# A change to a kernel

A Trainium2 kernel in Tile for eight cores. Each change is traced through the code before it is run; then its result is given, and at the end why.

## The inputs

From the reference program:

~~~python
kernel_name = 'mk_flamingo_gated_d1_seqx_r8_3b777a'
~~~

The reference program's inputs, by name, type and shape, before any split over the cores:

~~~text
x: bfloat16 [4, 256, 128]
ctx_2048: bfloat16 [4, 256, 256]
mask_BxS2_fk1: bfloat16 [4, 256]
g_xattn: bfloat16 [1]
g_ffn: bfloat16 [1]
L0_xattn_W_src: bfloat16 [256, 256]
L0_xattn_b_src: bfloat16 [256]
L0_xattn_W_tgt: bfloat16 [128, 128]
L0_xattn_b_tgt: bfloat16 [128]
L0_xattn_W_out: bfloat16 [128, 256]
L0_xattn_b_out: bfloat16 [128]
L0_ffn_router_w: bfloat16 [128, 8]
L0_ffn_router_b: bfloat16 [8]
L0_ffn_w1: bfloat16 [8, 128, 1024]
L0_ffn_b1: bfloat16 [8, 1024]
L0_ffn_w2: bfloat16 [8, 512, 128]
L0_ffn_b2: bfloat16 [8, 128]
~~~

## The kernel

This version passes the check below.

~~~python
from concourse import bass, mybir
BF = mybir.dt.bfloat16
F32 = mybir.dt.float32
I32 = mybir.dt.int32
U32 = mybir.dt.uint32
ALU = mybir.AluOpType
ACT = mybir.ActivationFunctionType
AX = mybir.AxisListType
def input_shard_spec():
    b = ("core_a", "core_b")
    return {
        "x": (b, "hbm", None),
        "ctx_2048": (b, None, None),
        "mask_BxS2_fk1": (b, None),
    }
def kernel(tc, ins, outs):
    nc = tc.nc
    out = outs[0]
    x, ctx, mask = ins["x"], ins["ctx_2048"], ins["mask_BxS2_fk1"]
    g_x, g_f = ins["g_xattn"], ins["g_ffn"]
    W_src, b_src = ins["L0_xattn_W_src"], ins["L0_xattn_b_src"]
    W_tgt, b_tgt = ins["L0_xattn_W_tgt"], ins["L0_xattn_b_tgt"]
    W_out, b_out = ins["L0_xattn_W_out"], ins["L0_xattn_b_out"]
    r_w, r_b = ins["L0_ffn_router_w"], ins["L0_ffn_router_b"]
    w1, b1 = ins["L0_ffn_w1"], ins["L0_ffn_b1"]
    w2, b2 = ins["L0_ffn_w2"], ins["L0_ffn_b2"]
    P = 128
    V, S, G, T = nc.vector, nc.scalar, nc.gpsimd, nc.tensor
    with tc.sbuf_pool(name="sb", bufs=1) as sb, tc.psum_pool(name="ps", bufs=7) as psp, tc.psum_pool(name="psw", bufs=1) as pswp, tc.manual_schedule():
        def bank(dt=F32):
            n = 512 if dt == F32 else 1024
            return psp.tile([P, n], dt, name="bank_bf" if dt == BF else "bank", tag="bank")
        def st(shape, dt, name):
            return sb.tile(shape, dt, name=name)
        def mm(out, lhsT, rhs, start, stop):
            T.matmul(out, lhsT=lhsT, rhs=rhs, start=start, stop=stop, skip_group_check=True)
        x_sb = st([P, P], BF, "x_sb")
        ctx_sb = st([P, 2, 256], BF, "ctx_sb")
        wsrc_sb = st([P, 2, 256], BF, "wsrc_sb")
        wtgt_sb = st([P, P], BF, "wtgt_sb")
        wout_sb = st([P, 256], BF, "wout_sb")
        mbc = st([P, 256], BF, "mbc")
        tmbc = st([P, P], BF, "tmbc")
        gg = st([P, 2], BF, "gg")
        bsrc = st([1, 256], BF, "bsrc")
        btgt = st([1, P], BF, "btgt")
        bout = st([1, P], BF, "bout")
        rb = st([P, 8], BF, "rb")
        rw = st([P, 8], BF, "rw")
        b1_sb = st([8, 1024], BF, "b1_sb")
        b2_sb = st([8, P], BF, "b2_sb")
        w1_sb = st([P, 8, 1024], BF, "w1_sb")
        w2_sb = st([P, 4, 8, P], BF, "w2_sb")
        ones = st([P, 512], BF, "ones")
        mones = st([P, P], BF, "mones")
        rones = st([P, P], BF, "rones")
        ident = st([P, P], BF, "ident")
        ident2 = st([P, P, 2], BF, "ident2")
        dsel = st([P, 8, P], BF, "dsel")
        pm = st([P, 2], F32, "pm")
        pmi = st([P, 2], I32, "pmi")
        iota8 = st([P, 8], F32, "iota8")
        epst = st([P, 1], F32, "epst")
        mone1 = st([P, 2], F32, "mone1")
        vaug = st([P, 2, 8, 17], BF, "vaug")
        nc.scalar.preload_act_table_set("natural_log_exp_and_others")
        nc.sync.dma_start(out=x_sb[:], in_=x[0, :, :])
        nc.scalar.dma_start(out=ctx_sb[:], in_=ctx[0, :, :].rearrange("(c p) f -> p c f", p=P))
        nc.sync.dma_start(out=wsrc_sb[:], in_=W_src[:, :].rearrange("(c p) f -> p c f", p=P))
        nc.scalar.dma_start(out=wtgt_sb[:], in_=W_tgt[:, :])
        pid = nc.sync.partition_id()
        nc.scalar.dma_start(out=wout_sb[:], in_=W_out[:, :])
        nc.sync.dma_start(out=tmbc[:], in_=mask[0, bass.ds((pid % 2) * P, P)].partition_broadcast(P))
        nc.sync.dma_start(out=gg[:, 0:1], in_=g_x[:].partition_broadcast(P))
        nc.sync.dma_start(out=gg[:, 1:2], in_=g_f[:].partition_broadcast(P))
        for e in range(0, 8, 2):
            nc.sync.dma_start(out=w1_sb[:, e : e + 2, :], in_=w1[e : e + 2, :, :].rearrange("e d f -> d e f"))
        for c in range(4):
            nc.sync.dma_start(out=w2_sb[:, c, :, :], in_=w2[:, c * P : (c + 1) * P, :].rearrange("e p d -> p e d"))
        G.dma_start(out=mbc[:], in_=mask[0, :].partition_broadcast(P))
        G.memset(ident[:], 1.0)
        G.affine_select(out=ident[:], in_=ident[:], pattern=[[-1, P]], compare_op=ALU.is_equal, fill=0.0, base=0, channel_multiplier=1)
        G.iota(pmi[:], pattern=[[0, 2]], base=0, channel_multiplier=1)
        G.dma_start(out=btgt[:], in_=b_tgt[:].unsqueeze(0))
        G.dma_start(out=bsrc[:], in_=b_src[:].unsqueeze(0))
        G.dma_start(out=bout[:], in_=b_out[:].unsqueeze(0))
        G.dma_start(out=rw[:], in_=r_w[:, :])
        G.dma_start(out=rb[:], in_=r_b[:].partition_broadcast(P))
        G.dma_start(out=b1_sb[:], in_=b1[:, :])
        G.dma_start(out=b2_sb[:], in_=b2[:, :])
        G.tensor_copy(ident2[:], ident[:].unsqueeze(2).to_broadcast([P, P, 2]))
        V.memset(ones[:], 1.0)
        V.memset(epst[:], 1e-5)
        V.memset(mone1[:], -1.0)
        V.memset(mones[:], -1.0)
        V.memset(rones[:], 1.0 / P)
        V.memset(vaug[:, :, :, 16:17], 1.0)
        V.tensor_scalar(out=pmi[:], in0=pmi[:], scalar1=16, scalar2=None, op0=ALU.bitwise_and)
        V.tensor_scalar(out=pm[:, 1:2], in0=pmi[:, 1:2], scalar1=1.0 / 64.0, scalar2=None, op0=ALU.mult)
        V.tensor_scalar(out=pm[:, 0:1], in0=pm[:, 1:2], scalar1=-1.0, scalar2=0.25, op0=ALU.mult, op1=ALU.add)
        warm = pswp.tile([P, 512], F32, name="warm")
        def fill(k, n=256):
            for _ in range(k):
                mm(warm[:, 0:n], ones[:, 0:P], ones[:, 0:n], True, True)
        def rstd_of(mv, nm):
            ln = st([P, 1], F32, nm + "_ln")
            rs = st([P, 1], F32, nm + "_rs")
            S.activation(ln[:], mv[:, 1:2], ACT.Ln, bias=epst[:])
            S.activation(rs[:], ln[:], ACT.Exp, scale=-0.5)
            return rs
        ctxT = st([P, 2, 256], BF, "ctxT")
        wkT = st([P, 2, P], BF, "wkT")
        wvT = st([P, 2, P], BF, "wvT")
        wqT = st([P, P], BF, "wqT")
        woT = st([P, 2, P], BF, "woT")
        xnT = st([P, P], BF, "xnT")
        mb = st([P, 256], BF, "mb")
        tmx = st([P, 2, P], BF, "tmx")
        kT = st([P, 256], BF, "kT")
        qx = st([P, 2, P], BF, "qx")
        xn = st([P, P], BF, "xn")
        bs1 = st([P, 6], F32, "bs1")
        mv1 = st([P, 2], F32, "mv1")
        fill(5, 512)
        V.bn_stats(bs1[:], x_sb[:])
        V.bn_aggr(mv1[:], bs1[:])
        rs1 = rstd_of(mv1, "ln1")
        ptA = bank(BF)
        for fc in range(2):
            for c in range(2):
                T.transpose(ptA[:, fc * 256 + c * P : fc * 256 + (c + 1) * P], ctx_sb[:, c, fc * P : (fc + 1) * P], ident[:])
        S.copy(ctxT[:, 0, :], ptA[:, 0:256])
        ptB = bank(BF)
        for fc in range(2):
            T.transpose(ptB[:, fc * P : (fc + 1) * P], wsrc_sb[:, 0, fc * P : (fc + 1) * P], ident[:])
        S.copy(wkT[:].rearrange("p a b -> p (a b)"), ptB[:, 0:256])
        T.transpose(ptB[:, 256 : 256 + P], wtgt_sb[:], ident[:])
        S.copy(wqT[:], ptB[:, 256 : 256 + P])
        V.tensor_scalar(out=xn[:], in0=x_sb[:], scalar1=mv1[:, 0:1], scalar2=rs1[:], op0=ALU.subtract, op1=ALU.mult)
        V.tensor_copy(ctxT[:, 1, :], ptA[:, 256:512])
        T.transpose(ptB[:, 256 + P : 512], xn[:], ident[:])
        V.tensor_copy(xnT[:], ptB[:, 256 + P : 512])
        V.tensor_scalar(out=mb[:], in0=mbc[:], scalar1=0.0, scalar2=-1e30, op0=ALU.is_equal, op1=ALU.mult)
        for i in range(2):
            V.tensor_scalar(out=tmx[:, i, :], in0=tmbc[:], scalar1=pm[:, i : i + 1], scalar2=None, op0=ALU.mult)
        pkq = bank()
        pk, pq = pkq[:, 0:256], pkq[:, 256 : 256 + P]
        mm(pq, btgt[:], ones[0:1, 0:P], True, False)
        mm(pk, bsrc[:, 0:P], ones[0:1, 0:256], False, False)
        for fc in range(2):
            mm(pk, wkT[:, fc, :], ctxT[:, fc, :], False, fc == 1)
        mm(pq, wqT[:], xnT[:], False, True)
        V.tensor_tensor(out=kT[:], in0=pk, in1=mbc[:], op=ALU.mult)
        V.tensor_tensor(out=qx[:], in0=pq.unsqueeze(1).to_broadcast([P, 2, P]), in1=tmx[:], op=ALU.mult)
        mx = st([P, 8], BF, "mx")
        R = st([P, 4, P, 2], BF, "R")
        at = st([P, 4, 2, 2, P], BF, "at")
        v1s = []
        for j in range(4):
            ps1 = bank()
            v1s.append(ps1[:].rearrange("p (i s) -> p i s", i=2))
            mm(v1s[j], ones[32 * j : 32 * j + 1, 0:P], mb[32 * j : 32 * j + 1, :].unsqueeze(1).to_broadcast([1, 2, 256]), True, False)
        for j in range(4):
            qd = slice(32 * j, 32 * j + 32)
            for i in range(2):
                mm(v1s[j][:, i, :], qx[qd, i, :], kT[qd, :], False, True)
        eg = st([P, 2], F32, "eg")
        tg = st([P, 2], F32, "tg")
        tgh = st([P, 1], F32, "tgh")
        G.tensor_scalar(out=eg[:], in0=gg[:], scalar1=40.0, scalar2=2.0, op0=ALU.min, op1=ALU.mult)
        S.activation(eg[:], eg[:], ACT.Exp)
        G.tensor_scalar(out=eg[:], in0=eg[:], scalar1=1.0, scalar2=None, op0=ALU.add)
        G.tensor_tensor(out=tg[:], in0=eg[:], in1=mone1[:], op=ALU.pow)
        G.tensor_scalar(out=tg[:], in0=tg[:], scalar1=-2.0, scalar2=1.0, op0=ALU.mult, op1=ALU.add)
        def make_R(j):
            (V if j >= 2 else G).tensor_tensor(
                out=R[:, j, :, :], in0=ident2[:], in1=mx[:, 2 * j : 2 * j + 2].unsqueeze(1).to_broadcast([P, P, 2]), op=ALU.mult
            )
        for j in range(4):
            V.tensor_reduce(out=mx[:, 2 * j : 2 * j + 2], in_=v1s[j], axis=AX.X, op=ALU.max)
            make_R(j)
        G.iota(iota8[:], pattern=[[1, 8]], base=0, channel_multiplier=0, allow_small_or_imprecise_dtypes=True)
        G.tensor_scalar(out=tgh[:], in0=tg[:, 1:2], scalar1=0.5, scalar2=None, op0=ALU.mult)
        G.iota(dsel[:], pattern=[[1, 8], [0, P]], base=0, channel_multiplier=0, allow_small_or_imprecise_dtypes=True)
        G.affine_select(out=dsel[:], in_=dsel[:], pattern=[[0, 8], [-1, P]], compare_op=ALU.is_equal, fill=-1.0, base=0, channel_multiplier=1)
        ptC = bank(BF)
        for fc in range(2):
            T.transpose(ptC[:, fc * P : (fc + 1) * P], wsrc_sb[:, 1, fc * P : (fc + 1) * P], ident[:])
        S.copy(wvT[:].rearrange("p a b -> p (a b)"), ptC[:, 0:256])
        for fc in range(2):
            T.transpose(ptC[:, 256 + fc * P : 256 + (fc + 1) * P], wout_sb[:, fc * P : (fc + 1) * P], ident[:])
        pv = bank()
        for c in range(2):
            mm(pv[:, 256 + c : 257 + c], mbc[0:1, c * P : (c + 1) * P], ones[0:1, 0:1], c == 0, True)
        mm(pv[:, 264:272], rones[:], rw[:], False, True)
        for c in range(2):
            mm(pv[:, c * P : (c + 1) * P], ones[0:1, 0:P], bsrc[:, P:256], False, False)
        mcol = st([P, 2], F32, "mcol")
        S.copy(mcol[:], pv[:, 256:258])
        fill(1, 512)
        for c in range(2):
            for fc in range(2):
                mm(pv[:, c * P : (c + 1) * P], ctxT[:, fc, c * P : (c + 1) * P], wvT[:, fc, :], False, fc == 1)
        for c in range(2):
            S.activation(vaug[:, c, :, 0:16], pv[:, c * P : (c + 1) * P].rearrange("p (h d) -> p h d", d=16), ACT.Copy, scale=mcol[:, c : c + 1])
        S.activation(woT[:].rearrange("p a b -> p (a b)"), ptC[:, 256:512], ACT.Copy, scale=tg[:, 0:1])
        boutg = st([1, P], BF, "boutg")
        S.activation(boutg[:], bout[:], ACT.Copy, scale=tg[0:1, 0:1])
        rwc = st([P, 8], F32, "rwc")
        V.tensor_tensor(out=rwc[:], in0=rw[:], in1=pv[:, 264:272], op=ALU.subtract)
        def scoresT(j):
            qd = slice(32 * j, 32 * j + 32)
            ps2 = bank()
            v2 = ps2[:].rearrange("p (c n) -> p c n", c=2)
            for c in range(2):
                mm(v2[:, c, :], mb[32 * j : 32 * j + 1, c * P : (c + 1) * P], ones[32 * j : 32 * j + 1, 0:256], c == 0, False)
            for c in range(2):
                mm(v2[:, c, :], kT[qd, c * P : (c + 1) * P], qx[qd, :, :].rearrange("p i t -> p (i t)"), False, False)
            return ps2
        def sub_exp(j, ps2):
            v2 = ps2[:].rearrange("p (c n) -> p c n", c=2)
            for c in range(2):
                mm(v2[:, c, :].rearrange("p (i t) -> p i t", i=2), mones[:], R[:, j, :, :].rearrange("p t i -> p i t"), False, True)
            S.activation(at[:, j, :, :, :].rearrange("p c i t -> p (c i t)"), ps2[:], ACT.Exp)
        def attnv(j):
            for i in range(2):
                for c in range(2):
                    mm(av[:, 2 * j + i, :], at[:, j, c, i, :], vaug[:, c, 2 * j + i, :], j == 0 and i == 0 and c == 0, c == 1)
        p2 = [scoresT(0), scoresT(1)]
        fill(2)
        sub_exp(0, p2[0])
        p2.append(scoresT(2))
        sub_exp(1, p2[1])
        p2.append(scoresT(3))
        pav = bank()
        av = pav[:, 0:136].rearrange("p (h d) -> p h d", d=17)
        sub_exp(2, p2[2])
        attnv(0)
        sub_exp(3, p2[3])
        attnv(1)
        px2 = bank()
        px2T = bank()
        mm(px2T[:, 0:P], x_sb[:], ident[:], True, False)
        mm(px2T[:, 0:P], boutg[:], ones[0:1, 0:P], False, False)
        mm(px2T[:, 0:P], woT[:, 0, :], xnT[:], False, False)
        mm(px2[:, 0:P], ident[:], x_sb[:], True, False)
        mm(px2[:, 0:P], ones[0:1, 0:P], boutg[:], False, False)
        mm(px2[:, 0:P], xnT[:], woT[:, 0, :], False, False)
        attnv(2)
        fill(1)
        attnv(3)
        fill(4)
        rc = st([P, 8], F32, "rc")
        V.reciprocal(rc[:].unsqueeze(2), av[:, :, 16:17])
        upd = st([P, 8, 16], BF, "upd")
        V.tensor_tensor(out=upd[:], in0=av[:, :, 0:16], in1=rc[:].unsqueeze(2).to_broadcast([P, 8, 16]), op=ALU.mult)
        pu = bank(BF)
        T.transpose(pu[:, 0:P], upd[:].rearrange("p h d -> p (h d)"), ident[:])
        fill(2)
        updT = st([P, P], BF, "updT")
        V.tensor_copy(updT[:], pu[:, 0:P])
        mm(px2T[:, 0:P], woT[:, 1, :], updT[:], False, True)
        mm(px2[:, 0:P], updT[:], woT[:, 1, :], False, True)
        x2T = st([P, P], F32, "x2T")
        S.copy(x2T[:], px2T[:, 0:P])
        x2 = st([P, P], F32, "x2")
        S.copy(x2[:], px2[:, 0:P])
        bs2 = st([P, 6], F32, "bs2")
        mv2 = st([P, 2], F32, "mv2")
        V.bn_stats(bs2[:], px2[:, 0:P])
        V.bn_aggr(mv2[:], bs2[:])
        rs2 = rstd_of(mv2, "ln2")
        fill(4)
        pl = bank()
        mm(pl[:, 0:8], x2T[:], rwc[:], True, True)
        x2n = st([P, P], BF, "x2n")
        G.tensor_scalar(out=x2n[:], in0=x2[:], scalar1=mv2[:, 0:1], scalar2=rs2[:], op0=ALU.subtract, op1=ALU.mult)
        nc.scalar.preload_act_table_set("exp_and_others")
        lg = st([P, 8], F32, "lg")
        V.scalar_tensor_tensor(out=lg[:], in0=pl[:, 0:8], scalar=rs2[:], in1=rb[:], op0=ALU.mult, op1=ALU.add)
        m8 = st([P, 8], F32, "m8")
        i8 = st([P, 8], U32, "i8")
        V.max(m8[:], lg[:])
        V.max_index(i8[:], m8[:], lg[:])
        D = st([P, 8, P], BF, "D")
        for q in range(2):
            V.tensor_scalar(out=D[:, 4 * q : 4 * q + 4, :], in0=dsel[:, 4 * q : 4 * q + 4, :], scalar1=i8[:, 0:1], scalar2=None, op0=ALU.is_equal)
        ohb = st([P, 8], BF, "ohb")
        V.tensor_scalar(out=ohb[:], in0=iota8[:], scalar1=i8[:, 0:1], scalar2=None, op0=ALU.is_equal)
        fill(8)
        xm = st([P, 8, P], BF, "xm")
        for q in range(2):
            pm_ = bank()
            mm(pm_[:], x2n[:], D[:, 4 * q : 4 * q + 4, :].rearrange("p e t -> p (e t)"), True, True)
            for r in range(2):
                e0 = 4 * q + 2 * r
                eng = S.copy if r == 0 else V.tensor_copy
                eng(xm[:, e0 : e0 + 2, :].rearrange("p e t -> p (e t)"), pm_[:, r * 256 : (r + 1) * 256])
        poh = bank()
        mm(poh[0:8, 0:P], ohb[:], ident[:], True, True)
        fill(2)
        ohT = st([8, P], BF, "ohT")
        ohT2 = st([8, P], BF, "ohT2")
        V.tensor_copy(ohT[:], poh[0:8, 0:P])
        V.tensor_scalar(out=ohT2[:], in0=poh[0:8, 0:P], scalar1=2.0, scalar2=None, op0=ALU.mult)
        aT = st([P, 4, P], BF, "aT")
        py = [None, None]
        def down(c):
            for q in range(2):
                if c == 0:
                    py[q] = bank()
                mm(py[q][:].rearrange("p (e d) -> p e d", e=4), aT[:, c, :], w2_sb[:, c, 4 * q : 4 * q + 4, :], c == 0, c == 3)
        for c in range(4):
            ph = bank()
            for e in range(8):
                for two in range(2):
                    f0 = two * 512 + c * P
                    mm(ph[:, two * P : (two + 1) * P], w1_sb[:, e, f0 : f0 + P], xm[:, e, :], e == 0 and two == 0, False)
            for two in range(2):
                f0 = two * 512 + c * P
                mm(ph[:, two * P : (two + 1) * P], b1_sb[:, f0 : f0 + P], ohT[:], False, True)
            th = st([P, P], BF, f"th{c}")
            S.activation(th[:], ph[:, P : 2 * P], ACT.Tanh, scale=0.5)
            V.scalar_tensor_tensor(out=aT[:, c, :], in0=th[:], scalar=1.0, in1=ph[:, 0:P], op0=ALU.add, op1=ALU.mult)
            if c > 0:
                down(c - 1)
        pz = bank()
        mm(pz[:, 0:P], ohT2[:], b2_sb[:], True, False)
        fill(3)
        down(3)
        yb = st([P, 8, P], BF, "yb")
        S.copy(yb[:, 0:4, :].rearrange("p e d -> p (e d)"), py[0][:])
        V.tensor_copy(yb[:, 4:8, :].rearrange("p e d -> p (e d)"), py[1][:])
        for e in range(8):
            mm(pz[:, 0:P], D[:, e, :], yb[:, e, :], False, e == 7)
        fin = st([P, P], BF, "fin")
        V.scalar_tensor_tensor(out=fin[:], in0=pz[:, 0:P], scalar=tgh[:], in1=x2[:], op0=ALU.mult, op1=ALU.add)
        every = st([P, 8, P], BF, "every")
        with tc.collective(replica_groups=[list(range(8))], shared_outs=[every[:]], sems=1) as cc:
            (recv,) = cc.sems
            cc.remote_dma_broadcast_einops(every[:], fin[:], remote_sem=recv, repeat="R (i k) d -> S (R i) k d", sizes={"k": 8})
            cc.wait_inc(recv, 16, acquire=[every[:]])
        nc.sync.dma_start(out=out[:, :, :].rearrange("b s d -> (b s) d").rearrange("(p k) d -> p k d", k=8), in_=every[:])
~~~

## The check

Each version is built for the chip and then run in the instruction-level simulator with its race detector on. The run must end, and the outputs must be finite and agree with the reference within bounds. A version can fail by a data race, a semaphore race, a deadlock, NaN or inf, wrong values, a read of memory that it has not written, or a refusal by the build. The simulator fills memory that was never written with NaN and refuses most reads of bytes that still belong to an earlier tile. Tile gives a tile its slot at its first write; tiles of one tag take their slots in the order in which the code first writes them, while other ready work may be reordered; a deadlock over slots is found when the kernel is built.

## Change 1, to the kernel above

~~~diff
--- before.py
+++ after.py
@@ -47,8 +47,10 @@
         bout = st([1, P], BF, "bout")
         rb = st([P, 8], BF, "rb")
         rw = st([P, 8], BF, "rw")
-        b1_sb = st([8, 1024], BF, "b1_sb")
-        b2_sb = st([8, P], BF, "b2_sb")
+        b1_sb = st([P, 1024], BF, "b1_sb")
+        b2_sb = st([P, P], BF, "b2_sb")
+        ohT = st([P, P], BF, "ohT")
+        ohT2 = st([P, P], BF, "ohT2")
         w1_sb = st([P, 8, 1024], BF, "w1_sb")
         w2_sb = st([P, 4, 8, P], BF, "w2_sb")
         ones = st([P, 512], BF, "ones")
@@ -70,9 +72,9 @@
         nc.scalar.dma_start(out=wtgt_sb[:], in_=W_tgt[:, :])
         pid = nc.sync.partition_id()
         nc.scalar.dma_start(out=wout_sb[:], in_=W_out[:, :])
+        nc.scalar.dma_start(out=gg[:, 0:1], in_=g_x[:].partition_broadcast(P))
+        nc.scalar.dma_start(out=gg[:, 1:2], in_=g_f[:].partition_broadcast(P))
         nc.sync.dma_start(out=tmbc[:], in_=mask[0, bass.ds((pid % 2) * P, P)].partition_broadcast(P))
-        nc.sync.dma_start(out=gg[:, 0:1], in_=g_x[:].partition_broadcast(P))
-        nc.sync.dma_start(out=gg[:, 1:2], in_=g_f[:].partition_broadcast(P))
         for e in range(0, 8, 2):
             nc.sync.dma_start(out=w1_sb[:, e : e + 2, :], in_=w1[e : e + 2, :, :].rearrange("e d f -> d e f"))
         for c in range(4):
@@ -86,8 +88,12 @@
         G.dma_start(out=bout[:], in_=b_out[:].unsqueeze(0))
         G.dma_start(out=rw[:], in_=r_w[:, :])
         G.dma_start(out=rb[:], in_=r_b[:].partition_broadcast(P))
-        G.dma_start(out=b1_sb[:], in_=b1[:, :])
-        G.dma_start(out=b2_sb[:], in_=b2[:, :])
+        G.memset(b1_sb[:], 0.0)
+        G.memset(b2_sb[:], 0.0)
+        G.memset(ohT[:], 0.0)
+        G.memset(ohT2[:], 0.0)
+        G.dma_start(out=b1_sb[0:8, :], in_=b1[:, :])
+        G.dma_start(out=b2_sb[0:8, :], in_=b2[:, :])
         G.tensor_copy(ident2[:], ident[:].unsqueeze(2).to_broadcast([P, P, 2]))
         V.memset(ones[:], 1.0)
         V.memset(epst[:], 1e-5)
@@ -125,45 +131,39 @@
         V.bn_stats(bs1[:], x_sb[:])
         V.bn_aggr(mv1[:], bs1[:])
         rs1 = rstd_of(mv1, "ln1")
-        ptA = bank(BF)
-        for fc in range(2):
-            for c in range(2):
-                T.transpose(ptA[:, fc * 256 + c * P : fc * 256 + (c + 1) * P], ctx_sb[:, c, fc * P : (fc + 1) * P], ident[:])
-        S.copy(ctxT[:, 0, :], ptA[:, 0:256])
-        ptB = bank(BF)
-        for fc in range(2):
-            T.transpose(ptB[:, fc * P : (fc + 1) * P], wsrc_sb[:, 0, fc * P : (fc + 1) * P], ident[:])
-        S.copy(wkT[:].rearrange("p a b -> p (a b)"), ptB[:, 0:256])
-        T.transpose(ptB[:, 256 : 256 + P], wtgt_sb[:], ident[:])
-        S.copy(wqT[:], ptB[:, 256 : 256 + P])
+        V.tensor_scalar(out=mb[:], in0=mbc[:], scalar1=0.0, scalar2=-1e30, op0=ALU.is_equal, op1=ALU.mult)
         V.tensor_scalar(out=xn[:], in0=x_sb[:], scalar1=mv1[:, 0:1], scalar2=rs1[:], op0=ALU.subtract, op1=ALU.mult)
-        V.tensor_copy(ctxT[:, 1, :], ptA[:, 256:512])
-        T.transpose(ptB[:, 256 + P : 512], xn[:], ident[:])
-        V.tensor_copy(xnT[:], ptB[:, 256 + P : 512])
-        V.tensor_scalar(out=mb[:], in0=mbc[:], scalar1=0.0, scalar2=-1e30, op0=ALU.is_equal, op1=ALU.mult)
+        def flip(dst_engine, dst, blocks):
+            pt = bank(BF)
+            n = len(blocks) * P
+            for k, blk in enumerate(blocks):
+                T.transpose(pt[:, k * P : (k + 1) * P], blk, ident[:])
+            return lambda: dst_engine(dst, pt[:, 0:n])
+        e0 = flip(S.copy, ctxT[:, 0, :], [ctx_sb[:, c, 0:P] for c in range(2)])
+        e1 = flip(V.tensor_copy, ctxT[:, 1, :], [ctx_sb[:, c, P : 2 * P] for c in range(2)])
+        e0()
+        e1()
+        e2 = flip(S.copy, wkT[:].rearrange("p a b -> p (a b)"), [wsrc_sb[:, 0, fc * P : (fc + 1) * P] for fc in range(2)])
+        e3 = flip(V.tensor_copy, xnT[:], [xn[:]])
+        e4 = flip(V.tensor_copy, wqT[:], [wtgt_sb[:]])
+        e2()
+        e3()
+        e4()
+        e5 = flip(S.copy, wvT[:].rearrange("p a b -> p (a b)"), [wsrc_sb[:, 1, fc * P : (fc + 1) * P] for fc in range(2)])
+        e5()
         for i in range(2):
             V.tensor_scalar(out=tmx[:, i, :], in0=tmbc[:], scalar1=pm[:, i : i + 1], scalar2=None, op0=ALU.mult)
-        pkq = bank()
-        pk, pq = pkq[:, 0:256], pkq[:, 256 : 256 + P]
+        fill(1, 512)
+        pkb = bank()
+        pqb = bank()
+        pk, pq = pkb[:, 0:256], pqb[:, 0:P]
         mm(pq, btgt[:], ones[0:1, 0:P], True, False)
-        mm(pk, bsrc[:, 0:P], ones[0:1, 0:256], False, False)
+        mm(pk, bsrc[:, 0:P], ones[0:1, 0:256], True, False)
         for fc in range(2):
             mm(pk, wkT[:, fc, :], ctxT[:, fc, :], False, fc == 1)
         mm(pq, wqT[:], xnT[:], False, True)
         V.tensor_tensor(out=kT[:], in0=pk, in1=mbc[:], op=ALU.mult)
         V.tensor_tensor(out=qx[:], in0=pq.unsqueeze(1).to_broadcast([P, 2, P]), in1=tmx[:], op=ALU.mult)
-        mx = st([P, 8], BF, "mx")
-        R = st([P, 4, P, 2], BF, "R")
-        at = st([P, 4, 2, 2, P], BF, "at")
-        v1s = []
-        for j in range(4):
-            ps1 = bank()
-            v1s.append(ps1[:].rearrange("p (i s) -> p i s", i=2))
-            mm(v1s[j], ones[32 * j : 32 * j + 1, 0:P], mb[32 * j : 32 * j + 1, :].unsqueeze(1).to_broadcast([1, 2, 256]), True, False)
-        for j in range(4):
-            qd = slice(32 * j, 32 * j + 32)
-            for i in range(2):
-                mm(v1s[j][:, i, :], qx[qd, i, :], kT[qd, :], False, True)
         eg = st([P, 2], F32, "eg")
         tg = st([P, 2], F32, "tg")
         tgh = st([P, 1], F32, "tgh")
@@ -172,103 +172,112 @@
         G.tensor_scalar(out=eg[:], in0=eg[:], scalar1=1.0, scalar2=None, op0=ALU.add)
         G.tensor_tensor(out=tg[:], in0=eg[:], in1=mone1[:], op=ALU.pow)
         G.tensor_scalar(out=tg[:], in0=tg[:], scalar1=-2.0, scalar2=1.0, op0=ALU.mult, op1=ALU.add)
+        e6 = flip(lambda o, i: S.activation(o, i, ACT.Copy, scale=tg[:, 0:1]), woT[:].rearrange("p a b -> p (a b)"), [wout_sb[:, fc * P : (fc + 1) * P] for fc in range(2)])
+        pv = bank()
+        for c in range(2):
+            mm(pv[:, 256 + c : 257 + c], mbc[0:1, c * P : (c + 1) * P], ones[0:1, 0:1], c == 0, True)
+        for c in range(2):
+            mm(pv[:, c * P : (c + 1) * P], ones[0:1, 0:P], bsrc[:, P:256], False, False)
+        mm(pv[:, 264:272], rones[:], rw[:], False, True)
+        for c in range(2):
+            for fc in range(2):
+                mm(pv[:, c * P : (c + 1) * P], ctxT[:, fc, c * P : (c + 1) * P], wvT[:, fc, :], False, fc == 1)
+        pvs = st([P, 16], F32, "pvs")
+        S.copy(pvs[:], pv[:, 256:272])
+        mcol = pvs[:, 0:2]
+        for c in range(2):
+            S.activation(vaug[:, c, :, 0:16], pv[:, c * P : (c + 1) * P].rearrange("p (h d) -> p h d", d=16), ACT.Copy, scale=mcol[:, c : c + 1])
+        e6()
+        boutg = st([1, P], BF, "boutg")
+        S.activation(boutg[:], bout[:], ACT.Copy, scale=tg[0:1, 0:1])
+        rwc = st([P, 8], F32, "rwc")
+        mx = st([P, 8], BF, "mx")
+        R = st([P, 4, P, 2], BF, "R")
+        at = st([P, 4, 2, 2, P], BF, "at")
+        qd = [slice(32 * j, 32 * j + 32) for j in range(4)]
+        q1 = [slice(32 * j, 32 * j + 1) for j in range(4)]
+        v1s = [None] * 4
+        def seed1(j):
+            ps1 = bank()
+            v1s[j] = ps1[:].rearrange("p (i s) -> p i s", i=2)
+            mm(v1s[j], ones[q1[j], 0:P], mb[q1[j], :].unsqueeze(1).to_broadcast([1, 2, 256]), True, False)
+        def score1(js):
+            for i in range(2):
+                for j in js:
+                    mm(v1s[j][:, i, :], qx[qd[j], i, :], kT[qd[j], :], False, True)
+        for j in range(3):
+            seed1(j)
+        score1(range(3))
+        V.tensor_reduce(out=mx[:, 0:2], in_=v1s[0], axis=AX.X, op=ALU.max)
+        v2s = [bank()[:].rearrange("p (c n) -> p c n", c=2) for j in range(4)]
+        for c in range(2):
+            for j in range(4):
+                mm(v2s[j][:, c, :], mb[q1[j], c * P : (c + 1) * P], ones[q1[j], 0:256], c == 0, False)
+        seed1(3)
+        score1([3])
+        for c in range(2):
+            for j in range(4):
+                mm(v2s[j][:, c, :], kT[qd[j], c * P : (c + 1) * P], qx[qd[j], :, :].rearrange("p i t -> p (i t)"), False, False)
         def make_R(j):
             (V if j >= 2 else G).tensor_tensor(
                 out=R[:, j, :, :], in0=ident2[:], in1=mx[:, 2 * j : 2 * j + 2].unsqueeze(1).to_broadcast([P, P, 2]), op=ALU.mult
             )
-        for j in range(4):
+        make_R(0)
+        for j in range(1, 4):
             V.tensor_reduce(out=mx[:, 2 * j : 2 * j + 2], in_=v1s[j], axis=AX.X, op=ALU.max)
             make_R(j)
+        V.tensor_tensor(out=rwc[:], in0=rw[:], in1=pvs[:, 8:16], op=ALU.subtract)
         G.iota(iota8[:], pattern=[[1, 8]], base=0, channel_multiplier=0, allow_small_or_imprecise_dtypes=True)
         G.tensor_scalar(out=tgh[:], in0=tg[:, 1:2], scalar1=0.5, scalar2=None, op0=ALU.mult)
         G.iota(dsel[:], pattern=[[1, 8], [0, P]], base=0, channel_multiplier=0, allow_small_or_imprecise_dtypes=True)
         G.affine_select(out=dsel[:], in_=dsel[:], pattern=[[0, 8], [-1, P]], compare_op=ALU.is_equal, fill=-1.0, base=0, channel_multiplier=1)
-        ptC = bank(BF)
-        for fc in range(2):
-            T.transpose(ptC[:, fc * P : (fc + 1) * P], wsrc_sb[:, 1, fc * P : (fc + 1) * P], ident[:])
-        S.copy(wvT[:].rearrange("p a b -> p (a b)"), ptC[:, 0:256])
-        for fc in range(2):
-            T.transpose(ptC[:, 256 + fc * P : 256 + (fc + 1) * P], wout_sb[:, fc * P : (fc + 1) * P], ident[:])
-        pv = bank()
-        for c in range(2):
-            mm(pv[:, 256 + c : 257 + c], mbc[0:1, c * P : (c + 1) * P], ones[0:1, 0:1], c == 0, True)
-        mm(pv[:, 264:272], rones[:], rw[:], False, True)
-        for c in range(2):
-            mm(pv[:, c * P : (c + 1) * P], ones[0:1, 0:P], bsrc[:, P:256], False, False)
-        mcol = st([P, 2], F32, "mcol")
-        S.copy(mcol[:], pv[:, 256:258])
-        fill(1, 512)
-        for c in range(2):
-            for fc in range(2):
-                mm(pv[:, c * P : (c + 1) * P], ctxT[:, fc, c * P : (c + 1) * P], wvT[:, fc, :], False, fc == 1)
-        for c in range(2):
-            S.activation(vaug[:, c, :, 0:16], pv[:, c * P : (c + 1) * P].rearrange("p (h d) -> p h d", d=16), ACT.Copy, scale=mcol[:, c : c + 1])
-        S.activation(woT[:].rearrange("p a b -> p (a b)"), ptC[:, 256:512], ACT.Copy, scale=tg[:, 0:1])
-        boutg = st([1, P], BF, "boutg")
-        S.activation(boutg[:], bout[:], ACT.Copy, scale=tg[0:1, 0:1])
-        rwc = st([P, 8], F32, "rwc")
-        V.tensor_tensor(out=rwc[:], in0=rw[:], in1=pv[:, 264:272], op=ALU.subtract)
-        def scoresT(j):
-            qd = slice(32 * j, 32 * j + 32)
-            ps2 = bank()
-            v2 = ps2[:].rearrange("p (c n) -> p c n", c=2)
+        def sub_exp(j):
             for c in range(2):
-                mm(v2[:, c, :], mb[32 * j : 32 * j + 1, c * P : (c + 1) * P], ones[32 * j : 32 * j + 1, 0:256], c == 0, False)
-            for c in range(2):
-                mm(v2[:, c, :], kT[qd, c * P : (c + 1) * P], qx[qd, :, :].rearrange("p i t -> p (i t)"), False, False)
-            return ps2
-        def sub_exp(j, ps2):
-            v2 = ps2[:].rearrange("p (c n) -> p c n", c=2)
-            for c in range(2):
-                mm(v2[:, c, :].rearrange("p (i t) -> p i t", i=2), mones[:], R[:, j, :, :].rearrange("p t i -> p i t"), False, True)
-            S.activation(at[:, j, :, :, :].rearrange("p c i t -> p (c i t)"), ps2[:], ACT.Exp)
+                mm(v2s[j][:, c, :].rearrange("p (i t) -> p i t", i=2), mones[:], R[:, j, :, :].rearrange("p t i -> p i t"), False, True)
+            S.activation(at[:, j, :, :, :].rearrange("p c i t -> p c (i t)"), v2s[j], ACT.Exp)
         def attnv(j):
             for i in range(2):
                 for c in range(2):
                     mm(av[:, 2 * j + i, :], at[:, j, c, i, :], vaug[:, c, 2 * j + i, :], j == 0 and i == 0 and c == 0, c == 1)
-        p2 = [scoresT(0), scoresT(1)]
         fill(2)
-        sub_exp(0, p2[0])
-        p2.append(scoresT(2))
-        sub_exp(1, p2[1])
-        p2.append(scoresT(3))
-        pav = bank()
-        av = pav[:, 0:136].rearrange("p (h d) -> p h d", d=17)
-        sub_exp(2, p2[2])
-        attnv(0)
-        sub_exp(3, p2[3])
-        attnv(1)
+        sub_exp(0)
+        fill(1)
+        sub_exp(1)
         px2 = bank()
         px2T = bank()
         mm(px2T[:, 0:P], x_sb[:], ident[:], True, False)
         mm(px2T[:, 0:P], boutg[:], ones[0:1, 0:P], False, False)
         mm(px2T[:, 0:P], woT[:, 0, :], xnT[:], False, False)
+        sub_exp(2)
         mm(px2[:, 0:P], ident[:], x_sb[:], True, False)
         mm(px2[:, 0:P], ones[0:1, 0:P], boutg[:], False, False)
         mm(px2[:, 0:P], xnT[:], woT[:, 0, :], False, False)
+        pav = bank()
+        av = pav[:, 0:136].rearrange("p (h d) -> p h d", d=17)
+        attnv(0)
+        sub_exp(3)
+        attnv(1)
         attnv(2)
-        fill(1)
+        fill(2)
         attnv(3)
         fill(4)
         rc = st([P, 8], F32, "rc")
         V.reciprocal(rc[:].unsqueeze(2), av[:, :, 16:17])
         upd = st([P, 8, 16], BF, "upd")
         V.tensor_tensor(out=upd[:], in0=av[:, :, 0:16], in1=rc[:].unsqueeze(2).to_broadcast([P, 8, 16]), op=ALU.mult)
-        pu = bank(BF)
-        T.transpose(pu[:, 0:P], upd[:].rearrange("p h d -> p (h d)"), ident[:])
+        updT = st([P, P], BF, "updT")
+        flip(V.tensor_copy, updT[:], [upd[:].rearrange("p h d -> p (h d)")])()
         fill(2)
-        updT = st([P, P], BF, "updT")
-        V.tensor_copy(updT[:], pu[:, 0:P])
+        mm(px2[:, 0:P], updT[:], woT[:, 1, :], False, True)
         mm(px2T[:, 0:P], woT[:, 1, :], updT[:], False, True)
-        mm(px2[:, 0:P], updT[:], woT[:, 1, :], False, True)
         x2T = st([P, P], F32, "x2T")
         S.copy(x2T[:], px2T[:, 0:P])
-        x2 = st([P, P], F32, "x2")
-        S.copy(x2[:], px2[:, 0:P])
         bs2 = st([P, 6], F32, "bs2")
         mv2 = st([P, 2], F32, "mv2")
         V.bn_stats(bs2[:], px2[:, 0:P])
         V.bn_aggr(mv2[:], bs2[:])
+        x2 = st([P, P], F32, "x2")
+        S.copy(x2[:], px2[:, 0:P])
         rs2 = rstd_of(mv2, "ln2")
         fill(4)
         pl = bank()
@@ -287,30 +296,21 @@
             V.tensor_scalar(out=D[:, 4 * q : 4 * q + 4, :], in0=dsel[:, 4 * q : 4 * q + 4, :], scalar1=i8[:, 0:1], scalar2=None, op0=ALU.is_equal)
         ohb = st([P, 8], BF, "ohb")
         V.tensor_scalar(out=ohb[:], in0=iota8[:], scalar1=i8[:, 0:1], scalar2=None, op0=ALU.is_equal)
-        fill(8)
+        fill(10)
         xm = st([P, 8, P], BF, "xm")
-        for q in range(2):
+        for q in range(4):
             pm_ = bank()
-            mm(pm_[:], x2n[:], D[:, 4 * q : 4 * q + 4, :].rearrange("p e t -> p (e t)"), True, True)
-            for r in range(2):
-                e0 = 4 * q + 2 * r
-                eng = S.copy if r == 0 else V.tensor_copy
-                eng(xm[:, e0 : e0 + 2, :].rearrange("p e t -> p (e t)"), pm_[:, r * 256 : (r + 1) * 256])
+            mm(pm_[:, 0:256], x2n[:], D[:, 2 * q : 2 * q + 2, :].rearrange("p e t -> p (e t)"), True, True)
+            eng = S.copy if q % 2 == 0 else V.tensor_copy
+            eng(xm[:, 2 * q : 2 * q + 2, :].rearrange("p e t -> p (e t)"), pm_[:, 0:256])
         poh = bank()
         mm(poh[0:8, 0:P], ohb[:], ident[:], True, True)
-        fill(2)
-        ohT = st([8, P], BF, "ohT")
-        ohT2 = st([8, P], BF, "ohT2")
-        V.tensor_copy(ohT[:], poh[0:8, 0:P])
-        V.tensor_scalar(out=ohT2[:], in0=poh[0:8, 0:P], scalar1=2.0, scalar2=None, op0=ALU.mult)
+        fill(1)
+        V.tensor_copy(ohT[0:8, :], poh[0:8, 0:P])
+        V.tensor_scalar(out=ohT2[0:8, :], in0=poh[0:8, 0:P], scalar1=2.0, scalar2=None, op0=ALU.mult)
         aT = st([P, 4, P], BF, "aT")
-        py = [None, None]
-        def down(c):
-            for q in range(2):
-                if c == 0:
-                    py[q] = bank()
-                mm(py[q][:].rearrange("p (e d) -> p e d", e=4), aT[:, c, :], w2_sb[:, c, 4 * q : 4 * q + 4, :], c == 0, c == 3)
-        for c in range(4):
+        py = []
+        def up(c):
             ph = bank()
             for e in range(8):
                 for two in range(2):
@@ -322,15 +322,25 @@
             th = st([P, P], BF, f"th{c}")
             S.activation(th[:], ph[:, P : 2 * P], ACT.Tanh, scale=0.5)
             V.scalar_tensor_tensor(out=aT[:, c, :], in0=th[:], scalar=1.0, in1=ph[:, 0:P], op0=ALU.add, op1=ALU.mult)
-            if c > 0:
-                down(c - 1)
+        def down(c):
+            for q in range(4):
+                if c == 0:
+                    py.append(bank())
+                mm(py[q][:, 0:256].rearrange("p (e d) -> p e d", e=2), aT[:, c, :], w2_sb[:, c, 2 * q : 2 * q + 2, :], c == 0, c == 3)
+        up(0)
+        up(1)
+        down(0)
+        up(2)
+        up(3)
+        down(1)
+        down(2)
         pz = bank()
         mm(pz[:, 0:P], ohT2[:], b2_sb[:], True, False)
-        fill(3)
         down(3)
         yb = st([P, 8, P], BF, "yb")
-        S.copy(yb[:, 0:4, :].rearrange("p e d -> p (e d)"), py[0][:])
-        V.tensor_copy(yb[:, 4:8, :].rearrange("p e d -> p (e d)"), py[1][:])
+        for q in range(4):
+            eng = S.copy if q % 2 == 0 else V.tensor_copy
+            eng(yb[:, 2 * q : 2 * q + 2, :].rearrange("p e d -> p (e d)"), py[q][:, 0:256])
         for e in range(8):
             mm(pz[:, 0:P], D[:, e, :], yb[:, e, :], False, e == 7)
         fin = st([P, P], BF, "fin")
~~~

### Trace

1. The hunks, in order.
 - `b1_sb` and `b2_sb` grow from 8 to 128 partitions. `ohT` and `ohT2` become [P, P] and are allocated early.
 - The two `gg` loads move from the sync queue to the scalar queue.
 - GpSimd memsets zero `b1_sb`, `b2_sb`, `ohT` and `ohT2`; the DMAs then fill rows 0:8.
 - The transposes become `flip` calls e0 to e5, one bank each. `mb` moves earlier.
 - `pkq` splits into `pkb` and `pqb`, each with a start flag.
 - e6 and `pv` move before the scores. `pvs` [P, 16] replaces `mcol` and also feeds `rwc`.
 - The scores are reordered through `seed1`, `score1` and `v2s`. `sub_exp` reads `v2s`, and `pav` and `px2` are reordered.
 - `xm` uses four banks of 256 columns. `py` uses four banks, and `up`/`down` are split.

2. Zero padding. Do rows 8:128 of `b1_sb` hold a value before `mm(ph..., b1_sb[:, f0 : f0 + P], ohT[:], ...)` contracts over 128 partitions? `G.memset(b1_sb[:], 0.0)` writes all of it, and the DMA then overwrites rows 0:8. Tile tracks that write-after-write. `ohT` and `ohT2` are zeroed the same way and written by V in `[0:8, :]`. The extra products are 0 times 0. In bytes, `b1_sb` already took 2048 per partition, since the allocator reserves on all partitions, so growth is negligible.

3. `gg`. Only the queue changes. Its reader, `G.tensor_scalar(out=eg[:], in0=gg[:]...`, follows in the code, so Tile's dependency covers both loads.

4. Bank sequence for tag `bank`, 7 slots, numbered by first write.
 - 1 e0, 2 e1, 3 e2, 4 e3, 5 e4, 6 e5, 7 `pqb`, 8 `pkb`, 9 e6, 10 `pv`.
 - 11 to 13 are `v1s[0..2]`, 14 to 17 are `v2s[0..3]`, and 18 is `v1s[3]`.
 - 19 `px2T`, 20 `px2`, 21 `pav`, 22 the `upd` flip, 23 `pl`.
 - 24 to 27 are `pm_`, 28 `poh`, 29 and 30 `ph` for c = 0 and 1.
 - 31 to 34 `py`, 35 and 36 `ph` for c = 2 and 3, 37 `pz`.

5. Can tensor work stall for ever on a slot? With `v1s[0..2]` and `v2s[0..3]` live, all seven slots are taken when `seed1(3)` comes. It needs `v1s[0]` to be released. `V.tensor_reduce(out=mx[:, 0:2], in_=v1s[0]...` stands before `seed1(3)` and needs only `score1(range(3))`, which is earlier on TensorE. Banks 14 to 17 need `pqb`, `pkb`, e6 and `pv` read out. Those readers (`kT`, `qx`, `e6()`, the `vaug` activations) all stand earlier. At the end, four `py`, two `ph` and `pz` make seven, and `pz` can take the bank of `ph` 1, whose readers were issued in `up(1)`. No cycle appears.

6. Row tiles. Seeds and scores for different j use partitions 32j, so they are different row tiles and may run together. The Trainium skill's PSUM page forbids different row tiles in one bank at once. Each j has its own bank (`v1s[j]`, `v2s[j]`), which keeps them apart. `sub_exp` uses all 128 rows on a bank that only row tile j wrote; it shares the row groups, so it follows in order.

7. Written bits in `v2s`. For c = 0 the start flag clears the whole bank; for c = 1 the start is False, so cleared bits mean overwrite. The kT/qx products and the `mones` products then add. The Exp reads [P, 2, 256] into `at` as [P, 2, 256], so the shapes agree and all 512 columns are written.

8. `pkb` and `pqb`. Each starts with True and accumulates in its own bank. `pk` is read over columns 0:256 and `pq` over 0:128, both written.

9. `pv`, column by column. `mm(pv[:, 256 + c : 257 + c], ...)` writes 256 (c = 0, start True) and 257 (c = 1). The bias matmuls write 0:128 and 128:256. `mm(pv[:, 264:272], rones[:], rw[:], ...)` writes 264 to 271. The `ctxT` products add on 0:256. The written set is therefore 0..257 and 264..271.

10. The new reader is `S.copy(pvs[:], pv[:, 256:272])`, 16 columns: 256 to 271. Who writes 258 to 263? No matmul names them. The start flag at column 256 does not help: the PSUM page says `first_mm` clears bits over the bank, not data, and sets bits only on the output's columns. The other matmuls address only their own columns.

11. What do those bytes hold? Columns 258..263 are bytes 1032 to 1055 of the bank. Earlier tenants fill little: a flip of two blocks covers 512 bytes and `pkb` covers 1024. So the bytes were either never written, and read as NaN, or belong to an earlier tile. Both are unwritten for `pv`. The old code copied `pv[:, 256:258]` and subtracted `pv[:, 264:272]` separately, so it skipped the gap.

12. Does it matter that the values go unused? `mcol = pvs[:, 0:2]` and `pvs[:, 8:16]` skip columns 2 to 7, so no NaN would reach an output. The read itself still happens on all 128 partitions, on every schedule, and for a copy like this one a read of unwritten memory is a failure in itself.

13. Later places, briefly.
 - `pm_` writes and reads 0:256.
 - `py[q]` is written as 2 experts by 128 and read over 0:256.
 - `poh` is written and read in rows 0:8, columns 0:P.
 - The `px2` and `px2T` accumulations begin with True.
 - `x2` is still copied before its GpSimd reader.

14. Weighing. The slots, row tiles and flags close. The certain fault is the 16-column copy over six unwritten columns of `pv`, met in the first half of the run. NaN as the label is second, since the read itself is refused. The forecast is a refused read of unwritten PSUM at `S.copy(pvs[:], pv[:, 256:272])`.

Verdict before the run: it reads memory that it has not written, or goes out of bounds (chance of passing: 5 in 100).

### Result

The version read memory that it had not written, or went out of bounds.

~~~text
concourse.bass_interp.WorkerFailure: Worker process crashed during simulation: 1 (exit code 1), 2 (exit code 1), 3 (exit code 1), 4 (exit code 1), 5 (exit code 1), 6 (exit code 1), 7 (exit code 1), 8 (exit code 1)
Worker 1 raised RuntimeError: Attempt to read data for psum tensor bank_252 (id: 11) accessed memory that's partially uninitialized
(The other workers' errors are in this exception's `raised`, and on stderr.)
~~~

## Trying a fix

Steps 9 to 11 found this fault. The message's partially uninitialized PSUM tensor `bank_252` (id 11) is likely `pv`, whose columns 258 to 263 no matmul writes. The repair can read only 256:258 and 264:272 and keep `pvs` as the early SBUF copy.

~~~diff
--- before.py
+++ after.py
@@ -184,5 +184,6 @@
                 mm(pv[:, c * P : (c + 1) * P], ctxT[:, fc, c * P : (c + 1) * P], wvT[:, fc, :], False, fc == 1)
         pvs = st([P, 16], F32, "pvs")
-        S.copy(pvs[:], pv[:, 256:272])
+        S.copy(pvs[:, 0:2], pv[:, 256:258])
+        S.copy(pvs[:, 8:16], pv[:, 264:272])
         mcol = pvs[:, 0:2]
         for c in range(2):
~~~

Both copies read only columns that matmuls have written, and they fill exactly the `pvs` columns that `mcol` and `rwc` read; columns 2 to 7 stay unread. No tile or bank is added, and `pv` is still released before the `v2s` tiles need its slot. The remaining risk is a second fault later in the reordered scores or the split expert banks, which the early crash hid. The slot and flag counts there close, so a pass is likely. Chance of passing: 88 in 100.

The patched version passed the check.

The run confirms that the two narrower copies end the refused read, and that the reordered scores and the split expert banks pass in the same version; no run tested those hunks alone, and the patched version was not run on a chip. The patch cures the fault: ScalarE no longer reads the gap. It gives up the single merged copy for two ScalarE instructions. `pvs` columns 2 to 7 stay unwritten and unread.

## Why change 1 failed

The deciding rule is the check's refusal to read memory that the version has not written, whether or not the values are used. The start flag at column 256 clears written bits, not data, as the Trainium skill's PSUM page states, so it supplies nothing for the gap.

Before the change, `S.copy(mcol[:], pv[:, 256:258])` and the `rwc` subtraction from `pv[:, 264:272]` each stayed on written columns.

On a chip no harm follows from this: the PSUM page lets ScalarE read old bytes, and the only uses, `pvs[:, 0:2]` and `pvs[:, 8:16]`, skip the six stray columns (not run).

The trace in hindsight. The forecast was right. Steps 9 and 10 decided it by listing the written columns against the 16 columns read. Step 11 left open whether the six columns were never written or held an earlier tile; the message's wording points to the former, and the tiles ahead of `pv` under the tag, none of which writes past byte 1023, agree with it. Step 12's claim that an unused stray read still fails is borne out. The closures on slots, row tiles and flags are consistent with the patched version passing with those lines unchanged.

To carry over. When several narrow PSUM reads are merged into one copy, list the columns each matmul writes in that tile and check that the merged range has no gap.
